# A change to a kernel

A Trainium2 kernel in Tile. Each change is traced through the code before it is run; then its result is given, and at the end why.

## The inputs

The reference program's inputs, by name, type and shape:

~~~text
L0_attn_hidden_states: float32 [8, 256, 256]
L0_attn_Wq: float32 [256, 256]
L0_attn_Wk: float32 [64, 256]
L0_attn_Wv: float32 [64, 256]
L0_attn_Wo: float32 [256, 256]
L0_ffn_gate_w: float32 [16, 256]
L0_ffn_expert_bias: float32 [16]
L0_ffn_w1: float32 [16, 256, 176]
L0_ffn_w2: float32 [16, 176, 256]
L0_ffn_w3: float32 [16, 256, 176]
L0_ffn_sw1: float32 [256, 352]
L0_ffn_sw2: float32 [352, 256]
L0_ffn_sw3: float32 [256, 352]
L0_c: float32 [8, 256]
L0_wmod: float32 [256, 1536]
~~~

## The kernel

This version passes the check below. Parts that the changes do not touch are left out, as marked.

~~~python
import math
from contextlib import ExitStack
import concourse.bass as bass
import concourse.tile as tile
from concourse import mybir
from concourse.masks import make_identity
from concourse._compat import with_exitstack
F32 = mybir.dt.float32
BF16 = mybir.dt.bfloat16
I32 = mybir.dt.int32
U32 = mybir.dt.uint32
AF = mybir.ActivationFunctionType
ALU = mybir.AluOpType
AX = mybir.AxisListType
PSUM = bass.MemoryType.PSUM
P = 128
B, S, HID = 8, 256, 256
NT = S // P
NK = HID // P
H, KV, D = 8, 2, 32
REP = H // KV
NH = H + 2 * KV
SW = 64
SCALAR = 256.0
QK_EPS = 1e-6
LN_EPS = 1e-5
SOFTCAP = 30.0
SIG_MIN = -87.0
E, INTER, NSH = 16, 176, 2
TOPK, G, TOPK_G = 4, 4, 2
EG = E // G
NE = E + NSH
NTOK = B * S
CAP = NTOK
MAXT = TOPK * NTOK // P + E - 1
W13 = 2 * INTER
HALF = INTER // 2
Q0 = P + SW
LIVE = P + Q0
HIDDEN = -16.0
ROW = HID + 2 * E
EARLY = 4
SH = NSH * INTER
SHC = [(c, min(P, SH - c)) for c in range(0, SH, P)]
WITHIN = "counts of tokens bound it: see MAXT and CAP"
ENG = mybir.EngineType
NOWHERE = float(1 << 20)
GROUPS = ((0, 1), (2, 3), (4, 5), (6,), (7,))
ORDERED = {ENG.PE, ENG.DVE, ENG.Activation}
BEHIND = mybir.DependencyInfo(mybir.DependencyClass.NoSync, mybir.DependencyReason.DATA)
# ... lines 51 to 69 left out
):
    nc = tc.nc
    const = ctx.enter_context(tc.tile_pool(name="const", bufs=1))
    keep = ctx.enter_context(tc.tile_pool(name="keep", bufs=B))
    mctx = ctx.enter_context(ExitStack())
    mp = mctx.enter_context(tc.tile_pool(name="modw", bufs=1, side="right"))
    c_sb = const.tile([B, HID], F32)
    nc.sync.dma_start(out=c_sb, in_=c_in)
    wmod_sb = mp.tile([P, NK, 6 * HID], F32)
    wmod_v = wmod.rearrange("(k p) n -> p k n", p=P)
    def load_mod(n):
        nc.sync.dma_start(
            out=wmod_sb[:, :, n * 512 : (n + 1) * 512], in_=wmod_v[:, :, n * 512 : (n + 1) * 512]
        )
    load_mod(0)
    xs = []
    for b in range(B):
        xs.append(keep.tile([P, NT, HID], F32, tag="x", name=f"x_{b}"))
    def load_x(b):
        nc.sync.dma_start(out=xs[b], in_=x_in[b].rearrange("(t p) d -> p t d", p=P))
    load_x(0)
    wqkv_sb = const.tile([P, NK, NH * D], F32)
    nc.sync.dma_start(out=wqkv_sb, in_=wqkvT.rearrange("(k p) n -> p k n", p=P))
    rope_sb = const.tile([P, NT, 2, D], F32)
    nc.sync.dma_start(out=rope_sb, in_=rope.rearrange("(t p) a d -> p t a d", p=P))
    load_x(1)
    for n in (1, 2):
        load_mod(n)
    wo_sb = const.tile([P, NK, HID], F32)
    nc.sync.dma_start(out=wo_sb, in_=woT.rearrange("(k p) n -> p k n", p=P))
    gw_sb = const.tile([P, NK, E], F32)
    nc.sync.dma_start(out=gw_sb, in_=gate_wT.rearrange("(k p) n -> p k n", p=P))
    bias_sb = const.tile([P, E], F32)
    nc.sync.dma_start(
        out=bias_sb,
        in_=expert_bias.rearrange("(o e) -> o e", o=1).to_broadcast([P, E]),
    )
    for b in range(2, B):
        load_x(b)
    ident = const.tile([P, P], F32)
    make_identity(nc, ident)
    nhalf = const.tile([P, NT * NH], F32)
    nc.gpsimd.memset(nhalf, -0.5)
    identb = const.tile([P, P], BF16)
    nc.gpsimd.tensor_copy(identb, ident)
    maskb = const.tile([P, LIVE], BF16)
    nc.gpsimd.memset(maskb, 0.0)
    for lo, n in ((0, P), (P, Q0)):
        nc.gpsimd.affine_select(
            out=maskb[:, lo : lo + n], in_=maskb[:, lo : lo + n], compare_op=ALU.is_ge, fill=HIDDEN,
            base=0, pattern=[[1, n]], channel_multiplier=-1,
        )
        nc.gpsimd.affine_select(
            out=maskb[:, lo : lo + n], in_=maskb[:, lo : lo + n], compare_op=ALU.is_ge, fill=HIDDEN,
            base=SW - 1, pattern=[[-1, n]], channel_multiplier=1,
        )
    pmask = const.tile([P, P], F32)
    nc.gpsimd.memset(pmask, -1.0)
    nc.scalar.activation(pmask, pmask, AF.Exp, scale=SOFTCAP)
    NPROB = 3
    probs = [const.tile([P, 2, P + S], F32, name=f"probs_{i}") for i in range(NPROB)]
    for pr in probs:
        nc.gpsimd.tensor_copy(
            pr[:, :, LIVE : P + S], pmask[:, 0 : S - Q0].unsqueeze(1).to_broadcast([P, 2, S - Q0])
        )
    lowG = const.tile([P, G, G], F32)
    nc.gpsimd.memset(lowG, 1.0)
    nc.gpsimd.affine_select(
        out=lowG, in_=lowG, compare_op=ALU.is_gt, fill=0.0,
        base=0, pattern=[[1, G], [-1, G]], channel_multiplier=0,
    )
    before = const.tile([P, P], F32)
    nc.gpsimd.memset(before, 1.0)
    nc.gpsimd.affine_select(
        out=before, in_=before, compare_op=ALU.is_gt, fill=0.0,
        base=0, pattern=[[1, P]], channel_multiplier=-1,
    )
    ones = const.tile([P, P], F32)
    nc.gpsimd.memset(ones, 1.0)
    mps_ctx = ctx.enter_context(ExitStack())
    mps = mps_ctx.enter_context(tc.tile_pool(name="modps", bufs=2, space=PSUM))
    st = const.tile([P, B, NT, 6], F32)
    mv = const.tile([P, B, NT, 2], F32)
    rs = const.tile([P, B, NT], F32)
    nmr = const.tile([P, B, NT], F32)
    def stats(b0, b1):
        for b in range(b0, b1):
            for t in range(NT):
                nc.vector.bn_stats(st[:, b, t, :], xs[b][:, t, :])
                nc.vector.bn_aggr(mv[:, b, t, :], st[:, b, t, :])
        nc.vector.tensor_scalar(rs[:, b0:b1], mv[:, b0:b1, :, 1], LN_EPS, None, ALU.add)
        n = (b1 - b0) * NT
        nc.gpsimd.tensor_tensor(
            rs[:, b0:b1], rs[:, b0:b1], nhalf[:, 0:n].rearrange("p (b t) -> p b t", t=NT), ALU.pow
        )
        nc.vector.scalar_tensor_tensor(
            nmr[:, b0:b1], mv[:, b0:b1, :, 0], -1.0, rs[:, b0:b1], ALU.mult, ALU.mult
        )
    gates = mp.tile([B, 2, HID], F32)
    modT = const.tile([P, 4, NK, B], F32)
    mod_sb = mp.tile([B, 6, HID], F32)
    pt = mps.tile([P, NK, B], F32, tag="pt", name="cT_ps")
    for k in range(NK):
        nc.tensor.transpose(pt[:, k, :], c_sb[:, k * P : (k + 1) * P], ident[:B, :B])
    cT = mp.tile([P, NK, B], F32)
    nc.vector.tensor_copy(cT, pt)
    sig = mp.tile([P, NK, B], F32)
    nc.vector.tensor_scalar(sig, cT, SIG_MIN, None, ALU.max)
    nc.scalar.activation(sig, sig, AF.Exp, scale=-1.0)
    nc.vector.tensor_scalar(sig, sig, 1.0, None, ALU.add)
    nc.vector.reciprocal(sig, sig)
    scT = mp.tile([P, NK, B], F32)
    nc.vector.tensor_tensor(scT, cT, sig, ALU.mult)
    stats(0, 1)
    mod_flat = mod_sb.rearrange("p a d -> p (a d)")
    def modulation(n):
        pm = mps.tile([B, 512], F32, tag="pm", name=f"mod_ps_{n}")
        for k in range(NK):
            nc.tensor.matmul(
                out=pm,
                lhsT=scT[:, k, :],
                rhs=wmod_sb[:, k, n * 512 : (n + 1) * 512],
                start=(k == 0),
                stop=(k == NK - 1),
            )
        nc.scalar.copy(mod_flat[:, n * 512 : (n + 1) * 512], pm)
    def columns(i, a):
        nc.vector.tensor_scalar(mod_sb[:, a + 1, :], mod_sb[:, a + 1, :], 1.0, None, ALU.add)
        pt2 = mps.tile([P, 2, NK, B], F32, tag="pt", name=f"modT_ps_{i}")
        for j in range(2):
            for k in range(NK):
                nc.tensor.transpose(
                    pt2[:, j, k, :], mod_sb[:, a + j, k * P : (k + 1) * P], ident[:B, :B]
                )
        nc.vector.tensor_copy(modT[:, i : i + 2], pt2)
    modulation(0)
    columns(0, 0)
    wv = wqkv_sb[:, :, (H + KV) * D :].rearrange("p k (h d) -> p k h d", d=D)
    wvm = mp.tile([P, NK, KV], F32)
    nc.vector.tensor_reduce(wvm, wv, AX.X, ALU.add)
    nc.vector.scalar_tensor_tensor(
        wv, wvm.unsqueeze(3).to_broadcast([P, NK, KV, D]), -1.0 / D, wv, ALU.mult, ALU.add
    )
    stats(1, 2)
    modulation(1)
    modulation(2)
    columns(2, 3)
    for i, a in enumerate((2, 5)):
        g = mod_sb[:, a, :]
        sgn = mp.tile([B, HID], F32, tag="sgn", name=f"sgn_{i}")
        nc.vector.tensor_scalar(sgn, g, 0.0, 2.0, ALU.is_ge, ALU.mult)
        mag = mp.tile([B, HID], F32, tag="mag", name=f"mag_{i}")
        nc.vector.scalar_tensor_tensor(mag, g, -1.0, g, ALU.mult, ALU.max)
        nc.vector.tensor_scalar(mag, mag, 0.25, None, ALU.max)
        nc.vector.scalar_tensor_tensor(gates[:, i, :], sgn, -1.0, mag, ALU.add, ALU.mult)
    gates_d = tc.dram_tile([2, B, HID], F32, name="gates_d")
    nc.sync.dma_start(out=gates_d.rearrange("a b d -> b a d"), in_=gates)
    def apart(ins, group):
        i = ins.ins if hasattr(ins, "ins") else ins
        if group in written:
            tc.declare_no_dep(i, group=group, reason="rows of their own")
        written.add(group)
        tc.add_to_no_dep_group(group, i)
    written = set()
    NB = NTOK // P
    acc = const.tile([P, E], F32)
    nc.vector.memset(acc, 0.0)
    first = const.tile([P, E], F32)
    nc.gpsimd.iota(
        first, pattern=[[CAP, E]], base=1, channel_multiplier=0,
        allow_small_or_imprecise_dtypes=True,
    )
    home = const.tile([P, NB], F32)
    for g in GROUPS:
        nc.gpsimd.iota(
            home[:, g[0] * NT : (g[-1] + 1) * NT], pattern=[[P - TOPK * NTOK, len(g) * NT]],
            base=g[0] * S - NTOK, channel_multiplier=1, allow_small_or_imprecise_dtypes=True,
        )
    tno = const.tile([E, MAXT], F32)
# ... lines 249 to 252 left out
    eno = const.tile([P, E], F32)
# ... lines 254 to 257 left out
    start = const.tile([E, 1], F32)
# ... lines 259 to 262 left out
    upto = const.tile([E, E], F32)
    nc.gpsimd.memset(upto, 1.0)
    nc.gpsimd.affine_select(
        out=upto, in_=upto, compare_op=ALU.is_ge, fill=0.0,
        base=0, pattern=[[1, E]], channel_multiplier=-1,
    )
    rows_d = tc.dram_tile([E * CAP + P, ROW], F32, name="rows_d")
    none = const.tile([P, ROW], F32)
    nc.gpsimd.memset(none[:, 0 : HID + E], 0.0)
    nc.gpsimd.memset(none[:, HID + E : ROW], NOWHERE)
    yt = tc.dram_tile([(TOPK * NTOK + MAXT * P), HID], F32, name="yt")
    apart_to = const.tile([P, MAXT], F32)
    nc.gpsimd.iota(
        apart_to, pattern=[[P, MAXT]], base=TOPK * NTOK, channel_multiplier=1,
        allow_small_or_imprecise_dtypes=True,
    )
    pno = const.tile([P, 1], F32)
    nc.gpsimd.iota(
        pno, pattern=[[0, 1]], base=0, channel_multiplier=1, allow_small_or_imprecise_dtypes=True,
    )
    mctx.close()
    mps_ctx.close()
    w13 = const.tile([P, NK, E, W13], F32)
    w2_sb = const.tile([HALF, 2, E, HID], F32)
    sw13_sb = const.tile([P, NK, 2, SH], F32)
    sw2_sb = const.tile([P, len(SHC), HID], F32)
    h2T = const.tile([P, NK, B, S], F32)
    def clear_rows():
        nc.sync.dma_start(
            out=rows_d[0 : E * CAP, :].rearrange("(e p) w -> p e w", e=E)[0:P],
            in_=none.unsqueeze(1).to_broadcast([P, E, ROW]),
        )
        nc.sync.dma_start(out=rows_d[E * CAP :, :], in_=none)
    def load_experts():
        for half, w in enumerate((sw1, sw3)):
            nc.sync.dma_start(
                out=sw13_sb[:, :, half, :], in_=w.rearrange("(k p) h -> p k h", p=P)
            )
        for i, (c, n) in enumerate(SHC):
            nc.sync.dma_start(out=sw2_sb[:n, i, :], in_=sw2[c : c + n, :])
        for e0 in range(0, E, EG):
            for half, w in enumerate((w1, w3)):
                for k in range(NK):
                    nc.sync.dma_start(
                        out=w13[:, k, e0 : e0 + EG, half * INTER : (half + 1) * INTER],
                        in_=w[e0 : e0 + EG, k * P : (k + 1) * P, :].rearrange("e p h -> p e h"),
                    )
        for i in range(2):
            nc.sync.dma_start(
                out=w2_sb[:, i], in_=w2[:, i * HALF : (i + 1) * HALF, :].rearrange("e p d -> p e d")
            )
    with ExitStack() as actx:
        actx.enter_context(tc.manual_schedule(engines=ORDERED))
        wk = actx.enter_context(tc.tile_pool(name="wk", bufs=2))
        ps_m = actx.enter_context(tc.tile_pool(name="ps_m", bufs=2, space=PSUM))
        ps_s = actx.enter_context(tc.tile_pool(name="ps_s", bufs=2, space=PSUM))
        ps_o = actx.enter_context(tc.tile_pool(name="ps_o", bufs=2, space=PSUM))
        def misc(name):
            return ps_m.tile([P, 512], F32, tag="mm", name=name)
        def transposed(src, name):
            pt = misc(f"pt_{name}").rearrange("p (k s) -> p k s", k=NK)
            for k in range(NK):
                for t in range(NT):
                    nc.tensor.transpose(
                        pt[:, k, t * P : (t + 1) * P], src[:, t, k * P : (k + 1) * P], ident
                    )
            return pt
        def modulate(dst, pt, i, b):
            for k in range(NK):
                nc.scalar.activation(
                    dst[:, k], pt[:, k], AF.Identity,
                    bias=modT[:, i, k, b : b + 1], scale=modT[:, i + 1, k, b : b + 1],
                )
        x1n, hTs, rs_q, qkvs, units, turned, pvs, ats, aTs, pws, x2n, pts, lgs, gas, hids, sqs, pays = (
            {} for _ in range(17)
        )
        puts = []
        powers = []
        def power(out, in_):
            powers.append(nc.gpsimd.tensor_tensor(out, in_, nhalf[:, 0 : in_.shape[-1]], ALU.pow))
        def put_some(n):
            for _ in range(min(n, len(puts))):
                put = puts.pop(0)()
                tc.add_manual_dep(
                    getattr(put, "ins", put), getattr(powers[-1], "ins", powers[-1]).name, BEHIND,
                    reason="powers first",
                )
        def norm_stage(b):
            xn = wk.tile([P, NT, HID], F32, tag="xn", name=f"xn_{b}")
            for t in range(NT):
                nc.scalar.activation(
                    xn[:, t, :], xs[b][:, t, :], AF.Identity,
                    bias=nmr[:, b, t : t + 1], scale=rs[:, b, t : t + 1],
                )
            x1n[b] = xn
        def turn_norm_stage(b):
            pt = transposed(x1n.pop(b), f"a{b}")
            hT = wk.tile([P, NK, S], F32, tag="hT", name=f"hT_{b}", bufs=1)
            modulate(hT, pt, 0, b)
            hTs[b] = hT
            ga = wk.tile([P, HID], F32, tag="ga", name=f"ga_{b}", bufs=3)
            nc.sync.dma_start(out=ga, in_=gates_d[0, b : b + 1, :].to_broadcast([P, HID]))
            gas[b] = ga
        def qkv_stage(b, t):
            hd = D // 2
            if t == 0:
                r = wk.tile([P, NT, H + KV, D], F32, tag="r", name=f"r_{b}", bufs=3)
                v = wk.tile([P, NT, KV, D], F32, tag="v", name=f"v_{b}", bufs=3)
                rs_q[b] = (r, v)
            r, v = rs_q[b]
            hT = hTs[b]
            pq = misc(f"pq_{b}_{t}")
            for k in range(NK):
                nc.tensor.matmul(
                    out=pq[:, 0 : NH * D],
                    lhsT=hT[:, k, t * P : (t + 1) * P],
                    rhs=wqkv_sb[:, k, :],
                    start=(k == 0),
                    stop=(k == NK - 1),
                )
            pqh = pq[:, 0 : NH * D].rearrange("p (h d) -> p h d", d=D)
            qk = pqh[:, 0 : H + KV, :]
            shape = [P, H + KV, D]
            nc.vector.tensor_tensor(
                r[:, t], qk, rope_sb[:, t, 0, :].unsqueeze(1).to_broadcast(shape), ALU.mult
            )
            rot = wk.tile([P, H + KV, D], F32, tag="rot", name=f"rot_{b}_{t}", bufs=1)
            for lo, hi in ((0, hd), (hd, 0)):
                nc.vector.tensor_tensor(
                    rot[:, :, lo : lo + hd], qk[:, :, hi : hi + hd],
                    rope_sb[:, t, 1, lo : lo + hd].unsqueeze(1).to_broadcast([P, H + KV, hd]),
                    ALU.mult,
                )
            nc.scalar.copy(v[:, t], pqh[:, H + KV : NH, :])
            nc.vector.tensor_tensor(r[:, t], r[:, t], rot, ALU.add)
        def centre_stage(b):
            r, v = rs_q[b]
            n = NT * (H + KV)
            rf = r.rearrange("p t h d -> p (t h) d")
            mean = wk.tile([P, n], F32, tag="mean", name=f"mean_{b}")
            nc.vector.tensor_reduce(mean, rf, AX.X, ALU.add)
            nc.vector.scalar_tensor_tensor(
                rf, mean.unsqueeze(2).to_broadcast([P, n, D]), -1.0 / D, rf, ALU.mult, ALU.add
            )
            m = NT * NH
            sq = wk.tile([P, m, D], F32, tag="sq", name=f"sq_{b}", bufs=1)
            nc.scalar.activation(sq[:, n:m, :], v.rearrange("p t h d -> p (t h) d"), AF.Square)
            nc.scalar.activation(sq[:, 0:n, :], rf, AF.Square)
            sqs[b] = sq
        def unit_stage(b):
            r, v = rs_q[b]
            sq = sqs.pop(b)
            rstd = wk.tile([P, NT * NH], F32, tag="rstd", name=f"rstd_{b}", bufs=3)
            nc.vector.tensor_reduce(rstd, sq, AX.X, ALU.add)
            nc.vector.tensor_scalar(rstd, rstd, D * QK_EPS, None, ALU.add)
            power(rstd, rstd)
            qkvs[b] = (r, v, rstd)
        def heads_stage(b):
            r, v, rstd = qkvs.pop(b)
            n = NT * (H + KV)
            rq = rstd[:, 0:n].rearrange("p (t h) -> p t h", t=NT)
            qn = wk.tile([P, NT, H, D], F32, tag="qn", name=f"qn_{b}", bufs=1)
            nc.vector.tensor_tensor(
                qn, r[:, :, 0:H, :],
                rq[:, :, 0:H].unsqueeze(3).to_broadcast([P, NT, H, D]), ALU.mult,
            )
            kn = wk.tile([P, NT, KV, REP, D], F32, tag="kn", name=f"kn_{b}", bufs=1)
            for t in range(NT):
                shape = [P, KV, REP, D]
                nc.vector.tensor_tensor(
                    kn[:, t], r[:, t, H : H + KV, :].unsqueeze(2).to_broadcast(shape),
                    rq[:, t, H : H + KV].unsqueeze(2).unsqueeze(3).to_broadcast(shape), ALU.mult,
                )
            va = wk.tile([P, NT, KV, D + 1], F32, tag="va", name=f"va_{b}", bufs=3)
            nc.gpsimd.memset(va[:, :, :, D : D + 1], 1.0)
            nc.vector.scalar_tensor_tensor(
                va[:, :, :, 0:D], v, math.sqrt(D),
                rstd[:, n:].rearrange("p (t h) -> p t h", t=NT).unsqueeze(3)
                .to_broadcast([P, NT, KV, D]), ALU.mult, ALU.mult,
            )
            units[b] = (qn, kn, va)
        def turn_stage(b):
            qn, kn, va = units.pop(b)
            qT = wk.tile([P, NK, S], F32, tag="qT", name=f"qT_{b}")
            kT = wk.tile([P, KV, S], F32, tag="kT", name=f"kT_{b}")
            pt = transposed(qn.rearrange("p t h d -> p t (h d)"), f"q{b}")
            nc.scalar.copy(qT, pt)
            pt = transposed(kn.rearrange("p t g r d -> p t (g r d)"), f"k{b}")
            nc.scalar.copy(kT, pt)
            turned[b] = (qT, kT, va)
        def scores(b, pr):
            qT, kT, va = turned[b]
            c = 2 * pr // REP
            ps = ps_s.tile([P, 2, 512], F32, tag="sc", name=f"sc_{b}_{pr}")
            for j in range(2):
                nc.tensor.matmul(
                    out=ps[:, j, 0:LIVE], lhsT=identb, rhs=maskb, start=True, stop=False,
                    skip_group_check=True,
                )
            for blk in range(2):
                for j in range(2):
                    r0 = ((2 * pr + j) % REP) * D
                    rows = slice(r0, r0 + D)
                    lo, n, q0 = ((P, Q0, 0), (0, P, P))[blk]
                    nc.tensor.matmul(
                        out=ps[:, j, lo : lo + n], lhsT=kT[rows, c, blk * P : (blk + 1) * P],
                        rhs=qT[rows, c, q0 : q0 + n], start=False, stop=True,
                        skip_group_check=True,
                    )
            th = probs[(4 * b + pr) % NPROB][:, :, 0:LIVE]
            nc.scalar.activation(
                th, ps[:, :, 0:LIVE], AF.Tanh, scale=SCALAR / math.sqrt(D) / SOFTCAP * D
            )
            nc.scalar.activation(th, th, AF.Exp, scale=SOFTCAP)
        def values(b, pr):
# ... lines 478 to 480 left out
            if pr % 2 == 0:
                pv = ps_o.tile([P, NT, REP, D + 1], F32, tag="pv", name=f"pv_{b}_{c}")
# ... lines 483 to 496 left out
        def average(b, c):
            pv = pvs.pop((b, c))
            if c == 0:
                ats[b] = wk.tile([P, NT, HID], F32, tag="at", name=f"at_{b}", bufs=1)
            at = ats[b][:, :, c * P : (c + 1) * P].rearrange("p t (h d) -> p t h d", d=D)
            rec = wk.tile([P, NT, REP], F32, tag="rec", name=f"rec_{b}_{c}")
            nc.vector.reciprocal(rec, pv[:, :, :, D])
            nc.vector.tensor_tensor(
                at, pv[:, :, :, 0:D], rec.unsqueeze(3).to_broadcast([P, NT, REP, D]), ALU.mult
            )
        def turn_average_stage(b):
            pts[b] = transposed(ats.pop(b), f"o{b}")
        def project_stage(b):
            aT = wk.tile([P, NK, S], F32, tag="aT", name=f"aT_{b}", bufs=1)
            nc.scalar.copy(aT, pts.pop(b))
            aTs[b] = aT
        def project_stage2(b):
            aT = aTs.pop(b)
            pw = misc(f"pw_{b}").rearrange("p (t d) -> p t d", t=NT)
            for t in range(NT):
                for k in range(NK):
                    nc.tensor.matmul(
                        out=pw[:, t, :], lhsT=aT[:, k, t * P : (t + 1) * P], rhs=wo_sb[:, k, :],
                        start=(k == 0), stop=(k == NK - 1),
                    )
            pws[b] = pw
        def residual_stage(b):
            ao = wk.tile([P, NT, HID], F32, tag="ao", name=f"ao_{b}", bufs=1)
            nc.vector.tensor_tensor(
                ao, pws.pop(b), gas.pop(b).unsqueeze(1).to_broadcast([P, NT, HID]), ALU.mult
            )
            nc.vector.tensor_tensor(xs[b], xs[b], ao, ALU.add)
            for t in range(NT):
                nc.vector.bn_stats(st[:, b, t, :], xs[b][:, t, :])
                nc.vector.bn_aggr(mv[:, b, t, :], st[:, b, t, :])
            nc.vector.tensor_scalar(rs[:, b], mv[:, b, :, 1], LN_EPS, None, ALU.add)
            power(rs[:, b], rs[:, b])
        def norm2_stage(b):
            xn = wk.tile([P, NT, HID], F32, tag="xn2", name=f"xn2_{b}", bufs=1)
            for t in range(NT):
                nc.vector.tensor_scalar(
                    xn[:, t, :], xs[b][:, t, :], mv[:, b, t, 0:1], rs[:, b, t : t + 1],
                    ALU.subtract, ALU.mult,
                )
            x2n[b] = xn
        def turn_norm2_stage(b):
            pts[b] = transposed(x2n.pop(b), f"f{b}")
        def modulate2_stage(b):
            modulate(h2T[:, :, b, :], pts.pop(b), 2, b)
        def gate_stage(b):
            pr = misc(f"pr_{b}")[:, 0 : NT * E].rearrange("p (t e) -> p t e", t=NT)
            for t in range(NT):
                for k in range(NK):
                    nc.tensor.matmul(
                        out=pr[:, t, :], lhsT=h2T[:, k, b, t * P : (t + 1) * P], rhs=gw_sb[:, k, :],
                        start=(k == 0), stop=(k == NK - 1),
                    )
            i = next(i for i, g in enumerate(GROUPS) if b in g)
            if b == GROUPS[i][0]:
                lgs[i] = wk.tile([P, 2 * NT, E], F32, tag="sg", name=f"sg_{i}", bufs=4)
            t0 = (b - GROUPS[i][0]) * NT
            nc.vector.tensor_scalar(lgs[i][:, t0 : t0 + NT], pr, SIG_MIN, None, ALU.max)
        def back_stage(b):
            i = next(i for i, g in enumerate(GROUPS) if b in g)
            if b == GROUPS[i][0]:
                pays[i] = wk.tile([P, 2 * NT, ROW], F32, tag="pay", name=f"pay_{i}", bufs=3)
            t0 = (b - GROUPS[i][0]) * NT
            pb = misc(f"pb_{b}").rearrange("p (t d) -> p t d", t=NT)
            for t in range(NT):
                for k in range(NK):
                    nc.tensor.transpose(
                        pb[:, t, k * P : (k + 1) * P], h2T[:, k, b, t * P : (t + 1) * P], ident
                    )
            nc.scalar.copy(pays[i][:, t0 : t0 + NT, 0:HID], pb)
        def shared_up(b0, i):
            c, n = SHC[i]
            if i == 0:
                hids[b0] = wk.tile([P, len(SHC), NT, S], F32, tag="hsh", name=f"hsh_{b0}", bufs=1)
            hsh = hids[b0]
            pus = ps_s.tile([P, 2, NT, S], F32, tag="sc", name=f"us_{b0}_{i}")
# ... lines 577 to 583 left out
            si = wk.tile([P, NT, S], F32, tag="qT", name=f"sis_{b0}_{i}")
            nc.scalar.activation(si[:n], pus[:n, 0], AF.Silu)
            nc.vector.tensor_tensor(hsh[:n, i], si[:n], pus[:n, 1], ALU.mult)
        def shared_down(b):
# ... lines 588 to 596 left out
            z = wk.tile([P, NT, HID], F32, tag="ao", name=f"z_{b}", bufs=1)
            gb = wk.tile([P, HID], F32, tag="gb", name=f"gb_{b}", bufs=1)
# ... lines 599 to 603 left out
        NX = 8 - TOPK
        GONE, NIL, DONE = -1e30, -2e30, -3e30
        masked = [const.tile([P, 2 * NT, E + NX], F32, name=f"masked_{i}") for i in range(2)]
        for m in masked:
            nc.vector.memset(m[:, :, E:], NIL)
        def route_stage(i):
            n = len(GROUPS[i]) * NT
            n0 = GROUPS[i][0] * NT
            def small(shape, tag):
                return wk.tile(
                    [P, 2 * NT, *shape], F32, tag=tag, name=f"{tag}_{i}", bufs=1
                )[:, 0:n]
# ... lines 616 to 686 left out
            idx = wk.tile([P, 2 * NT, TOPK], U32, tag="idx", name=f"idx_{i}", bufs=5)[:, 0:n]
            nc.vector.tensor_scalar(idx, rtop[:, :, 0:TOPK], -1.0, None, ALU.add)
            pay = pays.pop(i)[:, 0:n]
            def put(t, k):
                def issue():
                    ins = nc.gpsimd.indirect_dma_start(
                        out=rows_d[:, :],
                        out_offset=bass.IndirectOffsetOnAxis(ap=idx[:, t, k : k + 1], axis=0),
                        in_=pay[:, t, :], in_offset=None,
                    )
                    apart(ins, "put")
                    return ins
                return issue
# ... lines 700 to 712 left out
            nc.vector.tensor_tensor(
                pay[:, :, HID : HID + E], re, ws.unsqueeze(2).to_broadcast([P, n, E]), ALU.mult
            )
            puts.extend(put(t, k) for t in range(n) for k in range(TOPK))
        routes = []
        def route_some(n):
            for _ in range(n):
                if routes and next(routes[0], routes) is routes:
                    routes.pop(0)
        todo = [(shared_up, b0, i) for b0 in range(0, EARLY, NT) for i in range(len(SHC))]
        for b0 in range(EARLY - NT, -1, -NT):
            at_ = (b0 // NT + 1) * len(SHC)
            todo[at_:at_] = [(shared_down, b0), (shared_down, b0 + 1)]
        def shared_some(n):
            for _ in range(min(n, len(todo))):
                f, *args = todo.pop(0)
                f(*args)
        def when(f, b, *args):
            if 0 <= b < B:
                f(b, *args)
        for b in range(2):
            norm_stage(b)
            turn_norm_stage(b)
            for t in range(NT):
                qkv_stage(b, t)
            centre_stage(b)
            if b == 0:
                unit_stage(b)
                heads_stage(b)
                turn_stage(b)
        stats(2, B)
        norm_stage(2)
        for b in range(B + 2):
            when(scores, b, 0)
            when(unit_stage, b + 1)
            when(values, b - 1, 3)
            when(average, b - 1, 1)
            route_some(1)
            when(norm2_stage, b - 2)
            when(scores, b, 1)
            when(turn_norm_stage, b + 2)
            route_some(1)
            when(scores, b, 2)
            when(turn_average_stage, b - 1)
            when(values, b, 0)
            when(project_stage, b - 1)
            when(heads_stage, b + 1)
            when(qkv_stage, b + 2, 0)
            when(qkv_stage, b + 2, 1)
            when(scores, b, 3)
            when(project_stage2, b - 1)
            when(turn_norm2_stage, b - 2)
            when(norm_stage, b + 3)
            when(modulate2_stage, b - 2)
            put_some(1)
            when(values, b, 2)
            put_some(7)
            when(residual_stage, b - 1)
            when(turn_stage, b + 1)
            when(centre_stage, b + 2)
            route_some(1)
            when(values, b, 1)
            when(average, b, 0)
            when(back_stage, b - 2)
            when(gate_stage, b - 2)
            if b == 0:
                clear_rows()
                load_experts()
            for i, g in enumerate(GROUPS):
                if g[-1] == b - 2:
                    routes.append(route_stage(i))
            if b >= B - 1:
                route_some(2)
            if b == B:
                shared_some(10)
        route_some(99)
        put_some(len(puts))
        shared_some(99)
    tp = ctx.enter_context(tc.tile_pool(name="tp", bufs=1))
    tctx = ctx.enter_context(ExitStack())
    hp = tctx.enter_context(tc.tile_pool(name="hp", bufs=3))
    ps_u = ctx.enter_context(tc.tile_pool(name="ps_u", bufs=4, space=PSUM))
    ps_t = ctx.enter_context(tc.tile_pool(name="ps_t", bufs=2, space=PSUM))
    ps_y = ctx.enter_context(tc.tile_pool(name="ps_y", bufs=2, space=PSUM))
    pc = ps_t.tile([E, 8], F32, tag="t", name="pc")
    nc.tensor.matmul(out=pc[:, 0:1], lhsT=acc, rhs=ones[:, 0:1], start=True, stop=True)
    nti = tp.tile([E, 1], I32)
    nc.vector.tensor_scalar(nti, pc[:, 0:1], float(P - 1), None, ALU.add)
    nc.vector.tensor_scalar(nti, nti, P.bit_length() - 1, None, ALU.arith_shift_right)
    ntf = tp.tile([E, 1], F32)
    nc.vector.tensor_copy(ntf, nti)
    lastr = tp.tile([E, 1], F32)
    nc.vector.tensor_scalar(lastr, pc[:, 0:1], -float(P), 0.0, ALU.add, ALU.max)
    pc2 = ps_t.tile([E, 8], F32, tag="t", name="pc2")
    nc.tensor.matmul(out=pc2[:, 0:1], lhsT=upto, rhs=ntf, start=True, stop=True)
    cum = tp.tile([E, 1], F32)
    nc.vector.tensor_copy(cum, pc2[:, 0:1])
    prev = tp.tile([E, 1], F32)
    nc.vector.tensor_tensor(prev, cum, ntf, ALU.subtract)
    past = tp.tile([E, MAXT], F32)
    nc.vector.tensor_scalar(past, tno, cum, None, ALU.is_ge)
    mine = tp.tile([E, MAXT], F32)
    nc.vector.scalar_tensor_tensor(mine, tno, prev, past, ALU.is_ge, ALU.subtract)
    at_row = tp.tile([E, MAXT], F32)
    nc.vector.tensor_scalar(at_row, tno, prev, float(P), ALU.subtract, ALU.mult)
    again = tp.tile([E, MAXT], F32)
# ... lines 819 to 822 left out
    pj = ps_t.tile([P, 3, MAXT], F32, tag="t", name="pj")
# ... lines 824 to 826 left out
    tab = tp.tile([1, 2, MAXT], I32)
    nc.vector.tensor_scalar(tab[:, 1, :], pj[0:1, 1, :], float(E * CAP), None, ALU.add)
    whose = tp.tile([P, MAXT], F32)
    nc.vector.tensor_scalar(whose, pj[:, 0, :], float(E - 1), None, ALU.min)
    nc.vector.tensor_copy(tab[:, 0, :], whose[0:1, :])
    its = tp.tile([P, MAXT, E], F32)
# ... lines 833 to 836 left out
    done = tp.tile([P, MAXT], F32)
    nc.vector.tensor_scalar(done, pj[:, 2, :], pno, NOWHERE, ALU.is_gt, ALU.mult)
    xts, hts, sels = {}, {}, {}
    def fetch(j):
        r = nc.values_load(
            tab[0:1, 1, j : j + 1], engines=(ENG.SP,), min_val=0, max_val=E * CAP,
            skip_runtime_bounds_check_because=WITHIN,
        )
        x = hp.tile([P, ROW], F32, tag="xr", name=f"xr_{j}", bufs=6)
        nc.sync.dma_start(out=x, in_=rows_d[bass.ds(r, P), :])
        xts[j] = x
    def turn(j):
        x = xts[j]
        pt = ps_t.tile([P, NK, P], F32, tag="t", name=f"xt_{j}")
        for k in range(NK):
            nc.tensor.transpose(pt[:, k, :], x[:, k * P : (k + 1) * P], ident)
        xT = hp.tile([P, NK, P], F32, tag="xT", name=f"xT_{j}")
        nc.scalar.copy(xT, pt)
        xts[j] = xT
        both = hp.tile([P, 2, E], F32, tag="both", name=f"both_{j}")
# ... lines 857 to 860 left out
        sel = hp.tile([P, 2], F32, tag="sel", name=f"sel_{j}", bufs=6)
        nc.vector.tensor_reduce(sel, both, AX.X, ALU.add)
        to = hp.tile([P, 1], U32, tag="to", name=f"to_{j}", bufs=8)
# ... lines 864 to 867 left out
    def up(j):
# ... lines 869 to 873 left out
        pu = ps_u.tile([P, W13], F32, tag="u", name=f"u_{j}")
# ... lines 875 to 880 left out
        h = hp.tile([P, INTER], F32, tag="h", name=f"h_{j}")
# ... lines 882 to 884 left out
    def flip(j):
        h, e = hts[j]
        ph = ps_t.tile([HALF, 2, P], F32, tag="t", name=f"ph_{j}")
        for i in range(2):
            nc.tensor.transpose(ph[:, i, :], h[:, i * HALF : (i + 1) * HALF], ident)
        hT = hp.tile([HALF, 2, P], F32, tag="hT", name=f"hT_{j}")
        nc.scalar.copy(hT, ph)
        hts[j] = (hT, e)
    def down(j):
        h, e = hts.pop(j)
        py = ps_y.tile([P, HID], F32, tag="y", name=f"py_{j}")
        for i in range(2):
            nc.tensor.matmul(
                out=py, lhsT=h[:, i, :],
                rhs=w2_sb[:, i, bass.ds(e, 1), :].rearrange("p o d -> p (o d)"),
                start=(i == 0), stop=(i == 1),
            )
        sel, to = sels.pop(j)
        y = hp.tile([P, HID], F32, tag="yr", name=f"yr_{j}", bufs=4)
        nc.vector.tensor_scalar(y, py, sel[:, 0:1], None, ALU.mult)
        apart(
            nc.gpsimd.indirect_dma_start(
                out=yt[:, :], out_offset=bass.IndirectOffsetOnAxis(ap=to[:, 0:1], axis=0),
                in_=y, in_offset=None,
# ... lines 909 to 912 left out
    for i in range(MAXT + stages[-1][1]):
        for stage, late in stages:
            if 0 <= i - late < MAXT:
                stage(i - late)
    tctx.close()
    ep = ctx.enter_context(tc.tile_pool(name="ep", bufs=3))
    gots = {}
    def collect(b):
        got = ep.tile([P, NT, TOPK, HID], F32, tag="got", name=f"got_{b}")
        for k in range(TOPK):
            nc.sync.dma_start(
                out=got[:, :, k, :],
                in_=yt[k * NTOK + b * S : k * NTOK + (b + 1) * S, :].rearrange(
                    "(t p) d -> p t d", p=P
                ),
            )
        gb = ep.tile([P, HID], F32, tag="gb", name=f"gb_{b}")
        nc.sync.dma_start(out=gb, in_=gates_d[1, b : b + 1, :].to_broadcast([P, HID]))
        gots[b] = (got, gb)
    def combine(b, py=None):
        got, gb = gots.pop(b)
        o = ep.tile([P, NT, HID], F32, tag="o", name=f"o_{b}")
        nc.vector.tensor_tensor(o, got[:, :, 0, :], got[:, :, 1, :], ALU.add)
        o2 = ep.tile([P, NT, HID], F32, tag="o2", name=f"o2_{b}")
# ... lines 937 to 949 left out
    for b0 in range(EARLY, B, NT):
        hsh = ep.tile([P, len(SHC), NT, S], F32, tag="hsh", name=f"hsh_{b0}", bufs=2)
        for i, (c, n) in enumerate(SHC):
            pus = [ps_u.tile([P, NT, S], F32, tag="u", name=f"us_{b0}_{i}_{a}") for a in range(2)]
# ... lines 954 to 960 left out
            si = ep.tile([P, NT, S], F32, tag="sis", name=f"sis_{b0}_{i}", bufs=2)
            nc.scalar.activation(si[:n], pus[0][:n], AF.Silu)
            nc.vector.tensor_tensor(hsh[:n, i], si[:n], pus[1][:n], ALU.mult)
        for bb in range(NT):
            b = b0 + bb
            py = ps_y.tile([P, NT, HID], F32, tag="y", name=f"pz_{b}")
# ... lines 967 to 974 left out
def _rope_tables(np):
    inv = np.float32(1.0) / np.power(
        np.float32(1000000.0), np.arange(0, D, 2, dtype=np.float32) / np.float32(D)
    ).astype(np.float32)
    freqs = np.arange(S, dtype=np.float32)[:, None] * inv[None, :]
    cos, sin = np.cos(freqs), np.sin(freqs)
    return np.stack(
        [np.concatenate([cos, cos], -1), np.concatenate([-sin, sin], -1)], axis=1
    ).astype(np.float32)
def kernel(**inputs):
# ... lines 985 to 1011 left out
    for name, v in feeds:
        v = _np.ascontiguousarray(v)
        arrays[f"in_{name}_dram"] = v
        args.append(
            nc.dram_tensor(
# ... lines 1017 to 1019 left out
    args.append(nc.dram_tensor("out_0_dram", (B, S, HID), F32, kind="ExternalOutput").ap())
# ... lines 1021 to 1025 left out
~~~

## The check

Each version is built for the chip and then run in the instruction-level simulator with its race detector on. The run must end, and the outputs must be finite and agree with the reference within bounds. A version can fail by a data race, a semaphore race, a deadlock, NaN or inf, wrong values, a read of memory that it has not written, or a refusal by the build. The simulator fills memory that was never written with NaN and refuses most reads of bytes that still belong to an earlier tile. Tile gives a tile its slot at its first write; tiles of one tag take their slots in the order in which the code first writes them, while other ready work may be reordered; a deadlock over slots is found when the kernel is built.

## Change 1, to the kernel above

~~~diff
--- before.py
+++ after.py
@@ -93,8 +93,8 @@
     rope_sb = const.tile([P, NT, 2, D], F32)
     nc.sync.dma_start(out=rope_sb, in_=rope.rearrange("(t p) a d -> p t a d", p=P))
     load_x(1)
-    for n in (1, 2):
-        load_mod(n)
+    load_x(2)
+    load_mod(1)
     wo_sb = const.tile([P, NK, HID], F32)
     nc.sync.dma_start(out=wo_sb, in_=woT.rearrange("(k p) n -> p k n", p=P))
     gw_sb = const.tile([P, NK, E], F32)
@@ -104,7 +104,9 @@
         out=bias_sb,
         in_=expert_bias.rearrange("(o e) -> o e", o=1).to_broadcast([P, E]),
     )
-    for b in range(2, B):
+    load_x(3)
+    load_mod(2)
+    for b in range(4, B):
         load_x(b)
     ident = const.tile([P, P], F32)
     make_identity(nc, ident)
@@ -146,84 +148,13 @@
     )
     ones = const.tile([P, P], F32)
     nc.gpsimd.memset(ones, 1.0)
-    mps_ctx = ctx.enter_context(ExitStack())
-    mps = mps_ctx.enter_context(tc.tile_pool(name="modps", bufs=2, space=PSUM))
     st = const.tile([P, B, NT, 6], F32)
     mv = const.tile([P, B, NT, 2], F32)
     rs = const.tile([P, B, NT], F32)
     nmr = const.tile([P, B, NT], F32)
-    def stats(b0, b1):
-        for b in range(b0, b1):
-            for t in range(NT):
-                nc.vector.bn_stats(st[:, b, t, :], xs[b][:, t, :])
-                nc.vector.bn_aggr(mv[:, b, t, :], st[:, b, t, :])
-        nc.vector.tensor_scalar(rs[:, b0:b1], mv[:, b0:b1, :, 1], LN_EPS, None, ALU.add)
-        n = (b1 - b0) * NT
-        nc.gpsimd.tensor_tensor(
-            rs[:, b0:b1], rs[:, b0:b1], nhalf[:, 0:n].rearrange("p (b t) -> p b t", t=NT), ALU.pow
-        )
-        nc.vector.scalar_tensor_tensor(
-            nmr[:, b0:b1], mv[:, b0:b1, :, 0], -1.0, rs[:, b0:b1], ALU.mult, ALU.mult
-        )
-    gates = mp.tile([B, 2, HID], F32)
     modT = const.tile([P, 4, NK, B], F32)
-    mod_sb = mp.tile([B, 6, HID], F32)
-    pt = mps.tile([P, NK, B], F32, tag="pt", name="cT_ps")
-    for k in range(NK):
-        nc.tensor.transpose(pt[:, k, :], c_sb[:, k * P : (k + 1) * P], ident[:B, :B])
-    cT = mp.tile([P, NK, B], F32)
-    nc.vector.tensor_copy(cT, pt)
-    sig = mp.tile([P, NK, B], F32)
-    nc.vector.tensor_scalar(sig, cT, SIG_MIN, None, ALU.max)
-    nc.scalar.activation(sig, sig, AF.Exp, scale=-1.0)
-    nc.vector.tensor_scalar(sig, sig, 1.0, None, ALU.add)
-    nc.vector.reciprocal(sig, sig)
     scT = mp.tile([P, NK, B], F32)
-    nc.vector.tensor_tensor(scT, cT, sig, ALU.mult)
-    stats(0, 1)
-    mod_flat = mod_sb.rearrange("p a d -> p (a d)")
-    def modulation(n):
-        pm = mps.tile([B, 512], F32, tag="pm", name=f"mod_ps_{n}")
-        for k in range(NK):
-            nc.tensor.matmul(
-                out=pm,
-                lhsT=scT[:, k, :],
-                rhs=wmod_sb[:, k, n * 512 : (n + 1) * 512],
-                start=(k == 0),
-                stop=(k == NK - 1),
-            )
-        nc.scalar.copy(mod_flat[:, n * 512 : (n + 1) * 512], pm)
-    def columns(i, a):
-        nc.vector.tensor_scalar(mod_sb[:, a + 1, :], mod_sb[:, a + 1, :], 1.0, None, ALU.add)
-        pt2 = mps.tile([P, 2, NK, B], F32, tag="pt", name=f"modT_ps_{i}")
-        for j in range(2):
-            for k in range(NK):
-                nc.tensor.transpose(
-                    pt2[:, j, k, :], mod_sb[:, a + j, k * P : (k + 1) * P], ident[:B, :B]
-                )
-        nc.vector.tensor_copy(modT[:, i : i + 2], pt2)
-    modulation(0)
-    columns(0, 0)
-    wv = wqkv_sb[:, :, (H + KV) * D :].rearrange("p k (h d) -> p k h d", d=D)
-    wvm = mp.tile([P, NK, KV], F32)
-    nc.vector.tensor_reduce(wvm, wv, AX.X, ALU.add)
-    nc.vector.scalar_tensor_tensor(
-        wv, wvm.unsqueeze(3).to_broadcast([P, NK, KV, D]), -1.0 / D, wv, ALU.mult, ALU.add
-    )
-    stats(1, 2)
-    modulation(1)
-    modulation(2)
-    columns(2, 3)
-    for i, a in enumerate((2, 5)):
-        g = mod_sb[:, a, :]
-        sgn = mp.tile([B, HID], F32, tag="sgn", name=f"sgn_{i}")
-        nc.vector.tensor_scalar(sgn, g, 0.0, 2.0, ALU.is_ge, ALU.mult)
-        mag = mp.tile([B, HID], F32, tag="mag", name=f"mag_{i}")
-        nc.vector.scalar_tensor_tensor(mag, g, -1.0, g, ALU.mult, ALU.max)
-        nc.vector.tensor_scalar(mag, mag, 0.25, None, ALU.max)
-        nc.vector.scalar_tensor_tensor(gates[:, i, :], sgn, -1.0, mag, ALU.add, ALU.mult)
     gates_d = tc.dram_tile([2, B, HID], F32, name="gates_d")
-    nc.sync.dma_start(out=gates_d.rearrange("a b d -> b a d"), in_=gates)
     def apart(ins, group):
         i = ins.ins if hasattr(ins, "ins") else ins
         if group in written:
@@ -280,20 +211,20 @@
     nc.gpsimd.iota(
         pno, pattern=[[0, 1]], base=0, channel_multiplier=1, allow_small_or_imprecise_dtypes=True,
     )
-    mctx.close()
-    mps_ctx.close()
-    w13 = const.tile([P, NK, E, W13], F32)
-    w2_sb = const.tile([HALF, 2, E, HID], F32)
-    sw13_sb = const.tile([P, NK, 2, SH], F32)
-    sw2_sb = const.tile([P, len(SHC), HID], F32)
-    h2T = const.tile([P, NK, B, S], F32)
     def clear_rows():
         nc.sync.dma_start(
             out=rows_d[0 : E * CAP, :].rearrange("(e p) w -> p e w", e=E)[0:P],
             in_=none.unsqueeze(1).to_broadcast([P, E, ROW]),
         )
         nc.sync.dma_start(out=rows_d[E * CAP :, :], in_=none)
+    h2T = const.tile([P, NK, B, S], F32)
     def load_experts():
+        mctx.close()
+        wp = ctx.enter_context(tc.tile_pool(name="wp", bufs=1, side="right"))
+        w13 = wp.tile([P, NK, E, W13], F32)
+        w2_sb = wp.tile([HALF, 2, E, HID], F32)
+        sw13_sb = wp.tile([P, NK, 2, SH], F32)
+        sw2_sb = wp.tile([P, len(SHC), HID], F32)
         for half, w in enumerate((sw1, sw3)):
             nc.sync.dma_start(
                 out=sw13_sb[:, :, half, :], in_=w.rearrange("(k p) h -> p k h", p=P)
@@ -311,6 +242,7 @@
             nc.sync.dma_start(
                 out=w2_sb[:, i], in_=w2[:, i * HALF : (i + 1) * HALF, :].rearrange("e p d -> p e d")
             )
+        return w13, w2_sb, sw13_sb, sw2_sb
     with ExitStack() as actx:
         actx.enter_context(tc.manual_schedule(engines=ORDERED))
         wk = actx.enter_context(tc.tile_pool(name="wk", bufs=2))
@@ -347,6 +279,66 @@
                     getattr(put, "ins", put), getattr(powers[-1], "ins", powers[-1]).name, BEHIND,
                     reason="powers first",
                 )
+        def condition_stage(_):
+            pt = misc("cT_ps")[:, 0 : NK * B].rearrange("p (k b) -> p k b", k=NK)
+            for k in range(NK):
+                nc.tensor.transpose(pt[:, k, :], c_sb[:, k * P : (k + 1) * P], ident[:B, :B])
+            cT = wk.tile([P, NK, B], F32, tag="rec", name="cT")
+            nc.vector.tensor_copy(cT, pt)
+            sig = wk.tile([P, NK, B], F32, tag="rec", name="sig")
+            nc.vector.tensor_scalar(sig, cT, SIG_MIN, None, ALU.max)
+            nc.scalar.activation(sig, sig, AF.Exp, scale=-1.0)
+            nc.vector.tensor_scalar(sig, sig, 1.0, None, ALU.add)
+            nc.vector.reciprocal(sig, sig)
+            nc.vector.tensor_tensor(scT, cT, sig, ALU.mult)
+        def columns_stage(i):
+            pt = misc(f"modT_ps_{i}")[:, 0 : 2 * NK * B].rearrange("p (j k b) -> p j k b", j=2, k=NK)
+            for j in range(2):
+                for kb in range(NK):
+                    c0 = (3 * i + j) * HID + kb * P
+                    for k in range(NK):
+                        nc.tensor.matmul(
+                            out=pt[:, j, kb, :], lhsT=wmod_sb[:, k, c0 : c0 + P], rhs=scT[:, k, :],
+                            start=(k == 0), stop=(k == NK - 1),
+                        )
+            nc.vector.tensor_copy(modT[:, 2 * i], pt[:, 0])
+            nc.vector.tensor_scalar(modT[:, 2 * i + 1], pt[:, 1], 1.0, None, ALU.add)
+        def rows_stage(_):
+            pm = misc("gates_ps")[:B].rearrange("p (i d) -> p i d", i=2)
+            for i in range(2):
+                c0 = (3 * i + 2) * HID
+                for k in range(NK):
+                    nc.tensor.matmul(
+                        out=pm[:, i, :], lhsT=scT[:, k, :], rhs=wmod_sb[:, k, c0 : c0 + HID],
+                        start=(k == 0), stop=(k == NK - 1),
+                    )
+            g = mp.tile([B, 2, HID], F32)
+            nc.scalar.copy(g, pm)
+            sgn = mp.tile([B, 2, HID], F32)
+            nc.vector.tensor_scalar(sgn, g, 0.0, 2.0, ALU.is_ge, ALU.mult)
+            mag = mp.tile([B, 2, HID], F32)
+            nc.vector.scalar_tensor_tensor(mag, g, -1.0, g, ALU.mult, ALU.max)
+            nc.vector.tensor_scalar(mag, mag, 0.25, None, ALU.max)
+            nc.vector.scalar_tensor_tensor(g, sgn, -1.0, mag, ALU.add, ALU.mult)
+            nc.sync.dma_start(out=gates_d.rearrange("a b d -> b a d"), in_=g)
+        def fold_stage(_):
+            wv = wqkv_sb[:, :, (H + KV) * D :].rearrange("p k (h d) -> p k h d", d=D)
+            wvm = wk.tile([P, NK, KV], F32, tag="rec", name="wvm")
+            nc.vector.tensor_reduce(wvm, wv, AX.X, ALU.add)
+            nc.vector.scalar_tensor_tensor(
+                wv, wvm.unsqueeze(3).to_broadcast([P, NK, KV, D]), -1.0 / D, wv, ALU.mult, ALU.add
+            )
+        def moments(b):
+            for t in range(NT):
+                nc.vector.bn_stats(st[:, b, t, :], xs[b][:, t, :])
+                nc.vector.bn_aggr(mv[:, b, t, :], st[:, b, t, :])
+            nc.vector.tensor_scalar(rs[:, b], mv[:, b, :, 1], LN_EPS, None, ALU.add)
+            power(rs[:, b], rs[:, b])
+        def stats_stage(b):
+            moments(b)
+            nc.vector.scalar_tensor_tensor(
+                nmr[:, b], mv[:, b, :, 0], -1.0, rs[:, b], ALU.mult, ALU.mult
+            )
         def norm_stage(b):
             xn = wk.tile([P, NT, HID], F32, tag="xn", name=f"xn_{b}")
             for t in range(NT):
@@ -360,9 +352,6 @@
             hT = wk.tile([P, NK, S], F32, tag="hT", name=f"hT_{b}", bufs=1)
             modulate(hT, pt, 0, b)
             hTs[b] = hT
-            ga = wk.tile([P, HID], F32, tag="ga", name=f"ga_{b}", bufs=3)
-            nc.sync.dma_start(out=ga, in_=gates_d[0, b : b + 1, :].to_broadcast([P, HID]))
-            gas[b] = ga
         def qkv_stage(b, t):
             hd = D // 2
             if t == 0:
@@ -451,6 +440,10 @@
             nc.scalar.copy(kT, pt)
             turned[b] = (qT, kT, va)
         def scores(b, pr):
+            if pr == 0:
+                ga = wk.tile([P, HID], F32, tag="ga", name=f"ga_{b}", bufs=2)
+                nc.sync.dma_start(out=ga, in_=gates_d[0, b : b + 1, :].to_broadcast([P, HID]))
+                gas[b] = ga
             qT, kT, va = turned[b]
             c = 2 * pr // REP
             ps = ps_s.tile([P, 2, 512], F32, tag="sc", name=f"sc_{b}_{pr}")
@@ -526,11 +519,7 @@
                 ao, pws.pop(b), gas.pop(b).unsqueeze(1).to_broadcast([P, NT, HID]), ALU.mult
             )
             nc.vector.tensor_tensor(xs[b], xs[b], ao, ALU.add)
-            for t in range(NT):
-                nc.vector.bn_stats(st[:, b, t, :], xs[b][:, t, :])
-                nc.vector.bn_aggr(mv[:, b, t, :], st[:, b, t, :])
-            nc.vector.tensor_scalar(rs[:, b], mv[:, b, :, 1], LN_EPS, None, ALU.add)
-            power(rs[:, b], rs[:, b])
+            moments(b)
         def norm2_stage(b):
             xn = wk.tile([P, NT, HID], F32, tag="xn2", name=f"xn2_{b}", bufs=1)
             for t in range(NT):
@@ -730,18 +719,30 @@
         def when(f, b, *args):
             if 0 <= b < B:
                 f(b, *args)
-        for b in range(2):
-            norm_stage(b)
-            turn_norm_stage(b)
-            for t in range(NT):
-                qkv_stage(b, t)
-            centre_stage(b)
-            if b == 0:
-                unit_stage(b)
-                heads_stage(b)
-                turn_stage(b)
-        stats(2, B)
-        norm_stage(2)
+        when(condition_stage, 0)
+        when(stats_stage, 0)
+        when(columns_stage, 0)
+        when(norm_stage, 0)
+        when(turn_norm_stage, 0)
+        when(fold_stage, 0)
+        when(qkv_stage, 0, 0)
+        when(qkv_stage, 0, 1)
+        when(stats_stage, 1)
+        when(norm_stage, 1)
+        when(turn_norm_stage, 1)
+        when(centre_stage, 0)
+        when(rows_stage, 0)
+        when(unit_stage, 0)
+        when(qkv_stage, 1, 0)
+        when(qkv_stage, 1, 1)
+        when(stats_stage, 2)
+        when(norm_stage, 2)
+        when(heads_stage, 0)
+        when(turn_stage, 0)
+        when(centre_stage, 1)
+        when(columns_stage, 1)
+        clear_rows()
+        w13, w2_sb, sw13_sb, sw2_sb = load_experts()
         for b in range(B + 2):
             when(scores, b, 0)
             when(unit_stage, b + 1)
@@ -762,6 +763,7 @@
             when(scores, b, 3)
             when(project_stage2, b - 1)
             when(turn_norm2_stage, b - 2)
+            when(stats_stage, b + 3)
             when(norm_stage, b + 3)
             when(modulate2_stage, b - 2)
             put_some(1)
@@ -775,9 +777,6 @@
             when(average, b, 0)
             when(back_stage, b - 2)
             when(gate_stage, b - 2)
-            if b == 0:
-                clear_rows()
-                load_experts()
             for i, g in enumerate(GROUPS):
                 if g[-1] == b - 2:
                     routes.append(route_stage(i))
~~~

### Trace

1. Hunks in order.
 - Loads: `load_x(2)`, `load_mod(1)`, `load_x(3)`, `load_mod(2)`, then x 4..7.
 - The modulation prologue and pool `modps` go; `scT` stays in `mp`.
 - The four weight tiles move from `const` to a right-side pool `wp`, opened in `load_experts` after `mctx.close()`.
 - New stages: `condition_stage`, `columns_stage`, `rows_stage`, `fold_stage`, `moments`, `stats_stage`, on PSUM tag `mm` and SBUF tag `rec`.
 - `ga` moves to `scores(b, 0)`, bufs 3 to 2. `residual_stage` calls `moments`.
 - The lead-in order is rewritten; `clear_rows` and `load_experts` come before the loop; `stats_stage(b + 3)` joins it.

2. Are all inputs still loaded once? x: 0, 1, 2, 3, then `range(4, B)`. mod: 0, 1, 2. Each piece is 512 columns of 1536, so `wmod_sb` is complete.

3. Does `columns_stage` compute the same thing? `c0 = (3 * i + j) * HID + kb * P` gives 0, 128, 256, 384 for i=0 (parts 0, 1) and 768..1152 for i=1 (parts 3, 4), matching the removed `columns(0, 0)` and `columns(2, 3)`. `lhsT` is [128, 128] and `rhs` [128, 8], so the output is [128 columns, 8 batches], the layout that a transpose of the old row gave. `modT[:, 2 * i]` gets the shift and `modT[:, 2 * i + 1]` the scale plus 1. Both contraction chunks k are summed.

4. Several groups share one bank here: does a `start` destroy earlier results? Groups run one after another: (j, kb) finishes both k before the next start. The Trainium skill says that a first matmul clears the written bits over the bank and leaves the data. A finished group is never added to again, so its values survive. The same holds for `rows_stage` with i=0, 1: `c0` is 512 and 1280, parts 2 and 5. `pm[:, i, :]` is 256 floats, two fill 2 KiB. Each VectorE operation on this PSUM has one PSUM input and fp32 data.

5. PSUM space: `ps_m` 2 banks, `ps_s` 2 x 2 = 4 banks, `ps_o` 2 x 1 (264 floats each). That is 8, with `modps` gone altogether.

6. Do the `mm` slots cycle without a circular wait? First writes: cT_ps (slot 0), modT_ps_0 (1), a0 (0), pq_0_0 (1), pq_0_1 (0), a1 (1), gates_ps (0), pq_1_0 (1), pq_1_1 (0), q0, k0, modT_ps_1, strictly alternating in the simple case.
 - a0 waits for the cT copy on VectorE, emitted earlier.
 - pq_0_0 waits for the `modT` copies, emitted earlier.
 - gates_ps waits for readers of pq_0_1, all in `qkv_stage(0, 1)`.
 - pq_1_0 waits for `modulate` of a1 on ScalarE, which needs hT_1, which needs hT_0's matmuls, already issued on TensorE.
 No wait points to a later instruction of an ordered engine.

7. Do the ordered engines cross? VectorE: `centre_stage(0)`, then the gate operations, which wait for `nc.scalar.copy(g, pm)`. ScalarE puts that copy after the squares of batch 0, which need only earlier output, of `qkv_stage(0, t)` and `centre_stage(0)`. Then `unit_stage(0)` reads `sq`. `sq` has one buffer: sq_1 is written by `centre_stage(1)` after `unit_stage(0)` has reduced sq_0. `norm_stage(1)` waits for `stats_stage(1)`, whose VectorE work follows qkv(0,1); of the other ordered engines, qkv(0,1)'s VectorE work needs only TensorE output. xn_2 reuses xn_0, transposed long before; xn_3 at b=0 reuses xn_1.

8. Tag `rec`, 2 buffers: cT, sig, wvm, rec_0_0. wvm takes cT's slot; cT's last reader is the multiply into `scT`, earlier on VectorE. rec_0_0 takes sig's, also read out. Largest tile: 2 x 8 floats, 64 bytes.

9. Statistics coverage: prologue 0, 1, 2; loop b=0 gives 3, b=4 gives 7, then `when` stops. Each is before its `norm_stage`. Could `stats_stage(b + 3)` overwrite live `rs`? It writes index b+3; `norm2_stage(b - 2)` and `residual_stage(b - 1)` use others. `power(rs[:, b], ...)` has a last dimension of 2, so `nhalf[:, 0:2]` fits. `residual_stage` of a batch comes four iterations after its first statistics, so the second use of `rs[:, b]` follows `norm_stage`.

10. `ga` with 2 buffers: ga_b is written at `scores(b, 0)` and read in `residual_stage(b)` in iteration b+1. ga_0 slot 0, ga_1 slot 1; ga_2 needs slot 0, freed in iteration 1, before it in program order. Middle: ga_5 waits for ga_3, read in iteration 4. Last: ga_7 waits for residual(5) in iteration 6. `gas.pop(b)` finds its key: batch 7 is set at b=7, popped at b=8. The source `gates_d` is written by `rows_stage`, traced before `scores(0, 0)`, so the tracked DRAM dependency stands.

11. Does any `mp` tile get read after the close? `scT` and `wmod_sb` are last used in `columns_stage(1)`, immediately before `load_experts`. g, sgn, mag end in `rows_stage`; g's DMA is an accessor its release waits for. The weight DMAs overwrite that region only after those releases, and nothing there depends on the weights. On the SP queue ga_0 may sit behind these loads, which only delays it: columns_stage(1) needs no ga.

12. Is the pool nesting legal? Left side: const, keep, wk. Right side: mp closes, wp opens; `wp` hangs on `ctx` and outlives `actx`, with `wk` on the other side. The order on each side is last in, first out. `mctx.close()` inside the manual schedule is new, but no printed line forbids it.

13. Space: weights are 45056 + 32768 + 5632 + 3072 = 86528 bytes, moved from const to wp unchanged. Before the close, `mp` holds about 12288 + 3 x 2048 + 64 = 18496, less than wp. `ga` shrinks by 1024 bytes. The peak does not grow.

14. Names: `w13, w2_sb, sw13_sb, sw2_sb = load_experts()` binds at kernel level before `shared_up` runs at b=8, and before `up` and `down`. `h2T` is still defined. The unseen lines of `shared_up`, `shared_down` and `up` use those names and are not judged.

15. Put ordering: `powers[-1]` is a power traced before the put, so the added edge runs backwards in program order. `clear_rows` is still traced before any put, none of which exists before b=3.

16. Weighing: no certain fault was found. The riskiest new access is the weight load over the `mp` region, closed by `mctx.close()` following `when(columns_stage, 1)` and by the release waits. The residual risk is builder handling of pools crossing the manual schedule. The forecast is that the version passes.

Verdict before the run: it passes the check (chance of passing: 84 in 100).

### Result

The version passed the check. It also gave the right result on a Trainium2 chip.

## Why change 1 passed

A near version produced NaN or inf:

~~~text
NonfiniteError: gates_d_144 has 32768 nan elements, 100%
~~~

From that version to this one (the hunks that bear on the fault; 2 others are left out):

~~~diff
--- before.py
+++ after.py
@@ -353,7 +353,4 @@
             modulate(hT, pt, 0, b)
             hTs[b] = hT
-            ga = wk.tile([P, HID], F32, tag="ga", name=f"ga_{b}", bufs=3)
-            nc.sync.dma_start(out=ga, in_=gates_d[0, b : b + 1, :].to_broadcast([P, HID]))
-            gas[b] = ga
         def qkv_stage(b, t):
             hd = D // 2
@@ -444,4 +441,8 @@
             turned[b] = (qT, kT, va)
         def scores(b, pr):
+            if pr == 0:
+                ga = wk.tile([P, HID], F32, tag="ga", name=f"ga_{b}", bufs=2)
+                nc.sync.dma_start(out=ga, in_=gates_d[0, b : b + 1, :].to_broadcast([P, HID]))
+                gas[b] = ga
             qT, kT, va = turned[b]
             c = 2 * pr // REP
~~~

The easiest place to break is the read of `gates_d`. The change moves its writer, `nc.sync.dma_start(out=gates_d.rearrange("a b d -> b a d"), in_=g)`, out of the prologue and into `rows_stage`. The lead-in calls `when(rows_stage, 0)` after `when(turn_norm_stage, 0)` and `when(turn_norm_stage, 1)`.

The near version still loaded `ga` inside `turn_norm_stage`. For b = 0 and 1 that load is traced before any write of `gates_d`, so Tile has no write for it to depend on, and the DRAM still holds the simulator's NaN. The message fits: `gates_d` has 2 x 8 x 256 = 4096 elements, while `to_broadcast([P, HID])` reads 128 x 256 = 32768, all NaN. The message names the tensor but not the load; likely it is that of `ga_0`.

This version issues the load in `scores` under `if pr == 0:`. The first such call is in the loop, after `rows_stage`, so a tracked write precedes every read. The `pop` in `residual_stage(b)` comes one iteration later, so two slots are enough.

In the passing kernel the load stood in `turn_norm_stage` safely, because the prologue wrote `gates_d` earlier. The rule that a dependency exists only on an access traced before comes from Tile's tracking and the code; the NaN comes from the message.

The trace in hindsight. The forecast was right. Step 10 decided it: `gates_d` is written by `rows_stage`, traced before `scores(0, 0)`. Step 16 nevertheless named the weight load as the riskiest access.

Step 9 says residual "comes four iterations after its first statistics". That holds for batches 3 to 7 only; 0, 1 and 2 get theirs before the loop, and batch 0's residual runs in iteration 1.

Step 11 puts `columns_stage(1)` "immediately before `load_experts`"; `clear_rows()` stands between. Neither slip alters a conclusion.

Step 12 rested on "no printed line forbids it", a guess about the builder; the pass settles that closing `mp` and opening `wp` inside the manual schedule is accepted. Step 14 left unseen lines of `shared_up`, `shared_down` and `up` unjudged.

To carry over. When the only writer of a DRAM tile moves from a prologue into a later stage, list every load of that tile and check that each is traced after the writer's new place, the calls for the first batches included.
